# ScalarE step order in the attention and router pipeline: the token-norm rstd stage and the placement of the gate exponentials

A Trainium2 kernel in raw Bass, reviewed for correctness before it was run.

## The reference

~~~python
import numpy as np
import jax
import jax.numpy as jnp
def _softmax(x, axis=-1):
    return jax.nn.softmax(x, axis=axis)
def _gelu(x):
    return jax.nn.gelu(x, approximate=True)
def _silu(x):
    return jax.nn.silu(x)
def _sigmoid(x):
    return jax.nn.sigmoid(x)
def _layernorm(x, axis=-1, eps=1e-05):
    m = jnp.mean(x, axis=axis, keepdims=True)
    v = jnp.var(x, axis=axis, keepdims=True)
    return (x - m) / jnp.sqrt(v + eps)
def _scatter_add(tgt, idx, src, axis=0):
    return tgt.at[idx].add(src)
def _segment_sum(src, seg, n):
    return jax.ops.segment_sum(src, seg, n)
kernel_name = 'mk_metaformer_d1_conv_nchw512_r4_29a44b'
def setup_inputs(seed: int=0):
    np.random.seed(seed)
    _w = jnp.asarray
    def _rec_inputs():
        import jax
        import jax.numpy as jnp
        _gk = jax.random.key(seed)
        x = -0.0003482 + 1 * jax.random.normal(jax.random.fold_in(_gk, 1), (4, 128, 24, 24), jnp.float32)
        return x
    x = _rec_inputs()
    def _L0_conv_setup():
        import jax, jax.numpy as jnp
        import numpy as np
        HEADS = 8
        DIM = 128
        SCALE = (DIM // HEADS) ** (-0.5)
        key = jax.random.key(seed)
        k1, k2, k3, k4 = jax.random.split(key, 4)
        B, C, H, W = (4, DIM, 24, 24)
        x = jax.random.normal(k1, (B, C, H, W), dtype=jnp.float32)
        w_qkv = jax.random.normal(k2, (3 * DIM, DIM), dtype=jnp.float32) * DIM ** (-0.5)
        w_out = jax.random.normal(k3, (DIM, DIM), dtype=jnp.float32) * DIM ** (-0.5)
        b_out = jax.random.normal(k4, (DIM,), dtype=jnp.float32) * 0.01
        return {'x': x, 'w_qkv': w_qkv, 'w_out': w_out, 'b_out': b_out}
    _L0_conv_all = _L0_conv_setup()
    _L0_conv_in = {k: v for k, v in _L0_conv_all.items() if k in ('w_qkv', 'w_out', 'b_out')}
    del _L0_conv_all
    def _L0_ffn_setup():
        import jax, jax.numpy as jnp
        import numpy as np
        K = 2
        key = jax.random.key(seed)
        k1, k2, k3, k4 = jax.random.split(key, 4)
        B, L, D, H, E = (8, 256, 128, 256, 16)
        x = jax.random.normal(k1, (B, L, D), dtype=jnp.float32)
        W_gate = jax.random.normal(k2, (D, E), dtype=jnp.float32) * 0.02
        W1 = jax.random.normal(k3, (E, D, H), dtype=jnp.float32) * 0.02
        W2 = jax.random.normal(k4, (E, H, D), dtype=jnp.float32) * 0.02
        return {'x': x, 'W_gate': W_gate, 'W1': W1, 'W2': W2}
    _L0_ffn_all = _L0_ffn_setup()
    _L0_ffn_in = {k: v for k, v in _L0_ffn_all.items() if k in ('W_gate', 'W1', 'W2')}
    del _L0_ffn_all
    return {'x': x, 'L0_conv_w_qkv': _L0_conv_in['w_qkv'], 'L0_conv_w_out': _L0_conv_in['w_out'], 'L0_conv_b_out': _L0_conv_in['b_out'], 'L0_ffn_W_gate': _L0_ffn_in['W_gate'], 'L0_ffn_W1': _L0_ffn_in['W1'], 'L0_ffn_W2': _L0_ffn_in['W2']}
def reference(x, L0_conv_w_qkv, L0_conv_w_out, L0_conv_b_out, L0_ffn_W_gate, L0_ffn_W1, L0_ffn_W2):
    import jax
    import jax.numpy as jnp
    def _L0_conv_ref(x, w_qkv, w_out, b_out):
        import jax, jax.numpy as jnp
        import numpy as np
        HEADS = 8
        DIM = 128
        SCALE = (DIM // HEADS) ** (-0.5)
        b, c, h, w = x.shape
        heads = HEADS
        d = c // heads
        qkv = jnp.einsum('bchw,oc->bohw', x, w_qkv)
        qkv = qkv.reshape(b, 3, heads, d, h, w)
        qkv = jnp.transpose(qkv, (1, 0, 2, 4, 5, 3))
        q, k, v = (qkv[0], qkv[1], qkv[2])
        dots = jnp.einsum('bhxid,bhxjd->bhxij', q, k) * SCALE
        attn = jax.nn.softmax(dots, axis=-1)
        out = jnp.einsum('bhxij,bhxjd->bhxid', attn, v)
        out = jnp.transpose(out, (0, 1, 4, 2, 3)).reshape(b, heads * d, h, w)
        out = jnp.einsum('bchw,oc->bohw', out, w_out) + b_out[None, :, None, None]
        return out
    def _L0_ffn_ref(x, W_gate, W1, W2):
        import jax, jax.numpy as jnp
        import numpy as np
        K = 2
        B, L, D = x.shape
        E = W_gate.shape[1]
        xf = x.reshape(-1, D)
        T = xf.shape[0]
        probs = jax.nn.softmax(xf @ W_gate, axis=-1)
        top_g, top_i = jax.lax.top_k(probs, K)
        gates = jnp.zeros((T, E), dtype=x.dtype).at[jnp.arange(T)[:, None], top_i].set(top_g)
        def step(y, params):
            W1e, W2e, ge = params
            h = jax.nn.gelu(xf @ W1e, approximate=False)
            return (y + ge[:, None] * (h @ W2e), None)
        y0 = jnp.zeros((T, D), dtype=x.dtype)
        y, _ = jax.lax.scan(step, y0, (W1, W2, gates.T))
        return y.reshape(B, L, D)
    def _gn(v, G=32, eps=1e-05):
        B_, C_, H_, W_ = v.shape
        g = v.reshape(B_, G, C_ // G, H_, W_)
        m = jnp.mean(g, axis=(2, 3, 4), keepdims=True)
        s = jnp.var(g, axis=(2, 3, 4), keepdims=True)
        return ((g - m) / jnp.sqrt(s + eps)).reshape(v.shape)
    def _ln_c(v, eps=1e-06):
        m = jnp.mean(v, axis=1, keepdims=True)
        s = jnp.var(v, axis=1, keepdims=True)
        return (v - m) / jnp.sqrt(s + eps)
    def _ln_t(v, eps=1e-05):
        m = jnp.mean(v, axis=-1, keepdims=True)
        s = jnp.var(v, axis=-1, keepdims=True)
        return (v - m) / jnp.sqrt(s + eps)
    def _to_tokens(v):
        B_, C_, H_, W_ = v.shape
        return v.reshape(B_, C_, H_ * W_).transpose(0, 2, 1)
    def _from_tokens(t, like):
        B_, C_, H_, W_ = like.shape
        return t.transpose(0, 2, 1).reshape(B_, C_, H_, W_)
    x = x + _L0_conv_ref(_ln_c(x), L0_conv_w_qkv, L0_conv_w_out, L0_conv_b_out)
    t = _to_tokens(x)
    t = t + _L0_ffn_ref(_ln_t(t), L0_ffn_W_gate, L0_ffn_W1, L0_ffn_W2)
    x = _from_tokens(t, x)
    return x
_drawn_inputs = setup_inputs
def setup_inputs(seed=0):
    import zlib
    import numpy as np
    out = dict(_drawn_inputs(seed))
    spreads = {}
    factors = {'L0_conv_b_out': 5.786, 'L0_ffn_W_gate': 8.0, 'L0_ffn_W1': 8.0, 'L0_ffn_W2': 8.0}
    for name, (base, spread) in spreads.items():
        noise = np.random.default_rng([zlib.crc32(name.encode()), seed]).standard_normal(out[name].shape)
        drawn = base * np.exp(spread * noise) if base else spread * noise
        out[name] = jnp.asarray(drawn.astype(out[name].dtype))
    for name, factor in factors.items():
        out[name] = (out[name] * factor).astype(out[name].dtype)
    return out
~~~

## The kernel before

This version passed the check below.

Parts that the change does not touch are left out, as marked.

~~~python
from contextlib import ExitStack
import numpy as np
import concourse.bass as bass
from concourse import mybir
F32 = mybir.dt.float32
BF16 = mybir.dt.bfloat16
I32 = mybir.dt.int32
U32 = mybir.dt.uint32
ALU = mybir.AluOpType
ACT = mybir.ActivationFunctionType
AX = mybir.AxisListType
P = 128
B, C, H, W = 4, 128, 24, 24
HEADS = 8
HD = C // HEADS
SCALE = HD ** -0.5
E = 16
HID = 256
NHALF = HID // P
EPS_C = 1e-6
EPS_T = 1e-5
TOK = B * H * W
RG = 4
WP = 32
GT = RG * W
NG = 3
CT = NG * GT
CR = NG * RG
NCH = TOK // CT
HF = 2
HQ = HEADS // HF
NP = HEADS // 2
TOPK = 2
TS = 128
CAP = TOK + TS
RW = C + 4
ID, GATE = C, C + 1
NT = (TOPK * TOK + E * (TS - 1)) // TS + 1
XB = 8
WB = 4
HEAD = NT % XB
LOOPS = NT // XB - 1
YROWS = TOPK * TOK
WARM = 10
KEEP = 3
IN_RANGE = "clamped where the tile table is worked out"
SKIP = 8192
def build(nc, x, w_qkv, w_out, b_out, w_gate, w1, w2, out):
    x_v = x.rearrange("b c h w -> c b (h w)")
    out_v = out.rearrange("b c h w -> c b (h w)")
    slots = nc.dram_tensor("slots", (E * CAP, RW), F32, kind="Internal").ap()
    y_rows = nc.dram_tensor("y_rows", (YROWS, C), F32, kind="Internal").ap()
    ctx = ExitStack()
    with ctx:
        def sb(name, shape, dt=F32):
            return ctx.enter_context(nc.sbuf_tensor(name, shape, dt))
        def sem(name):
            return ctx.enter_context(nc.semaphore(name))
# ... lines 59 to 153 left out
        NY = TOK // P
        FB = 4
        YB = [(m, min(m + FB, NY)) for m in range(0, NY, FB)]
# ... lines 157 to 159 left out
        ps = ctx.enter_context(nc.psum_tensor("ps", [P, 8 * 512], F32))
# ... lines 161 to 163 left out
        TL = ps[0:GT, TR_B * 512:TR_B * 512 + NG * (C + E)]
        POS = ps[0:GT, POS_B * 512:POS_B * 512 + NG * E]
        CNT = ps[0:P, POS_B * 512 + 64:POS_B * 512 + 64 + E]
        TAB = ps[0:P, POS_B * 512 + 128:POS_B * 512 + 128 + 3 * NT]
# ... lines 168 to 239 left out
        NCST = 12
        CREDIT = 1
        TPI = 2
        def has(k):
            return not isinstance(k, int) or 0 <= k < NCH
        def steps(eng, step):
            for n in range(-3, 1):
                step(n, n % 2)
            with eng.Fori(0, (NCH - 4) // 2) as i:
                for j in (1, 2):
                    step(i * 2 + j, j % 2)
            for n in range(NCH - 3, NCH + 1):
                step(n, n % 2)
        def tiles(eng, step, last=NT):
            for j in range(HEAD):
                step(0, j)
            with eng.Fori(0, LOOPS) as i:
                for j in range(HEAD, HEAD + XB):
                    step(i, j)
            for t in range(HEAD + LOOPS * XB, last):
                step(0, t)
        def used(i, j):
            return i * 16 + 16 * (j // XB + 1)
        block = ctx.enter_context(nc.Block())
        @block.sync
        def _(sp):
            sp.dma_start(wqkv_sb[:, :, :], w_qkv.rearrange("(a o) c -> o a c", a=3)).then_inc(s_win, 16)
            sp.dma_start(x_sb[:, 0:TOK // B], x_v[:, 0, :]).then_inc(s_xin[0], 16)
            sp.dma_start(x_sb[:, TOK // B:].rearrange("c (b n) -> c b n", b=B - 1),
                         x_v[:, 1:, :]).then_inc(s_xin[1], 16)
            sp.wait_ge(s_cstv, 2)
            sp.dma_start(slots.rearrange("(e p) w -> p e w", e=E)[0:TS, :, :],
                         pad_rows[:, :].unsqueeze(1).broadcast_to([P, E, RW])).then_inc(s_pre, 16)
            sp.wait_ge(s_xin[1], 16)
            sp.dma_start(w_sb[:, :, 0:HID], w1.rearrange("e d h -> d e h")).then_inc(s_wl, 16)
            for f in range(NHALF):
                sp.dma_start(w_sb[:, :, HID + f * C:HID + (f + 1) * C],
                             w2[:, f * P:(f + 1) * P, :].rearrange("e p d -> p e d")).then_inc(s_wl, 16)
            sp.sem_inc(s_free, TPI)
            with sp.Fori(0, NCH // TPI) as i:
                for c in range(TPI):
                    sp.wait_ge(s_scat[c], i * (16 * TOPK * NG) + 16 * TOPK * NG)
                    sp.sem_inc(s_free, 1)
            sp.wait_ge(s_tab, 1)
            sp.wait_ge(s_pre, 16)
            sp.wait_ge(s_scat[0], 16 * TOPK * NG * NCH // 2)
            sp.wait_ge(s_scat[1], 16 * TOPK * NG * NCH // 2)
            def load(off, i, j):
                sp.dma_start(xs[j % XB][:, :], slots[bass.DynSlice(off, TS), :]).then_inc(s_ld[j % XB], 16)
            def offsets(t, n):
                return nc.values_load_multi_w_load_instructions(
                    rowoff[0:1, bass.ds(t, n)], engines=(sp.engine,), min_val=0, max_val=E * CAP - TS,
                    skip_runtime_bounds_check_because=IN_RANGE)[1]
            for j0 in range(0, XB, 4):
                for j, off in enumerate(offsets(j0, 4)):
                    load(off, 0, j0 + j)
            def reload(i, j, off):
                t = i * XB + j
                sp.wait_ge(s_trx, t + 1)
                sp.wait_ge(s_ret, t + 1)
                load(off, i, j)
            for j, off in enumerate(offsets(XB, HEAD)):
                reload(0, j, off)
            with sp.Fori(0, LOOPS) as i:
                for j, off in enumerate(offsets(i * XB + HEAD + XB, XB)):
                    reload(i, HEAD + j, off)
            for b in range(XB):
                sp.wait_ge(s_ysc[b], 16 * len(range(b, NT, XB)))
            y_v = y_rows.rearrange("(k n p) d -> p k n d", k=TOPK, p=P)
            for b, (n0, n1) in enumerate(YB):
                for k in range(TOPK):
                    sp.dma_start(yk[:, k, n0 * C:n1 * C].rearrange("p (n d) -> p n d", d=C),
                                 y_v[:, k, n0:n1, :]).then_inc(s_yk[b], 16)
            for b in range(B):
                sp.wait_ge(s_fin, -(-(b + 1) * (TOK // B) // (FB * P)))
                sp.dma_start(out_v[:, b, :], fin[:, b * (TOK // B):(b + 1) * (TOK // B)]).then_inc(s_out, 16)
            sp.wait_ge(s_out, 16 * B)
        @block.gpsimd
        def _(pool):
            g = nc.gpsimd
            for free in (s_ids, s_tcp):
                pool.sem_inc(free, CREDIT)
            g.memset(chunk_step[:, :, :], float(CT))
            g.memset(ident[:, :], 0.0).then_inc(s_cst, 1)
            g.memset(tri[:, :], 0.0).then_inc(s_cst, 1)
            g.memset(hmask[:, :], 1.0).then_inc(s_cst, 1)
            pool.wait_ge(s_cst, 3)
            g.affine_select(out=ident[:, :], in_=ident[:, :], compare_op=ALU.not_equal, fill=1.0,
                            base=0, pattern=[[-1, P]], channel_multiplier=1).then_inc(s_cst, 1)
            g.affine_select(out=tri[:, :], in_=tri[:, :], compare_op=ALU.is_ge, fill=1.0,
                            base=0, pattern=[[-1, GT]], channel_multiplier=1).then_inc(s_cst, 1)
            g.affine_select(out=hmask[:, :], in_=hmask[:, :], compare_op=ALU.is_ge, fill=0.0,
                            base=0, pattern=[[-HD, HEADS]], channel_multiplier=1).then_inc(s_cst, 1)
            pool.wait_ge(s_cst, 6)
            g.affine_select(out=hmask[:, :], in_=hmask[:, :], compare_op=ALU.is_ge, fill=0.0,
                            base=HD - 1, pattern=[[HD, HEADS]], channel_multiplier=-1).then_inc(s_cst, 1)
            exact = dict(allow_small_or_imprecise_dtypes=True)
            g.iota(iota_e[:, :], pattern=[[1, E]], base=0, channel_multiplier=0, **exact).then_inc(s_cst, 1)
            g.iota(ebase[:, :], pattern=[[CAP, E]], base=0, channel_multiplier=0, **exact).then_inc(s_cst, 1)
            g.iota(ids[:, :, :], pattern=[[TOK, TOPK], [GT, NG]], base=0, channel_multiplier=1,
                   **exact).then_inc(s_cst, 1)
            g.iota(iota_s[:, :], pattern=[[0, 1]], base=0, channel_multiplier=TS, **exact).then_inc(s_cst, 1)
            g.iota(iota_p[:, :], pattern=[[0, 1]], base=0, channel_multiplier=1, **exact).then_inc(s_cst, 1)
            pool.wait_ge(s_pre, 16)
            def step(n, c):
                if has(n):
                    pool.wait_ge(s_t, n + 1)
                    pool.sem_inc(s_carrier, 1)
                    g.tensor_copy(t_sb[:, bass.ds(n * CT, CT)], tc[c][:, :]).then_inc(s_tcp, 1)
                m, o = n - 1, 1 - c
                if has(m):
                    pool.wait_ge(s_rows, m + 1)
                    pool.sem_inc(s_carrier, 1)
                    g.tensor_copy(rows[o][:, 1, :, 0:C], rows[o][:, 0, :, 0:C]).then_inc(s_rows2, 1)
                    pool.wait_ge(s_rows2, m + 1)
                    pool.wait_ge(s_meta, m + 1)
                    g.tensor_tensor(ids[:, :, :], ids[:, :, :], chunk_step[:, :, :], ALU.add).then_inc(s_ids, 1)
                    for k in range(TOPK):
                        for gr in range(NG):
                            g.indirect_dma_start(
                                out=slots[:, :],
                                out_offset=bass.IndirectOffsetOnAxis(
                                    ap=dest[o][:, k * NG + gr:k * NG + gr + 1], axis=0),
                                in_=rows[o][:, k, gr, :], in_offset=None).then_inc(s_scat[o], 16)
            steps(pool, step)
            def scatter_outputs(i, j):
                b = j % XB
                pool.wait_ge(s_y, i * XB + j + 1)
                pool.sem_inc(s_carrier, 1)
                g.indirect_dma_start(
                    out=y_rows[:, :], out_offset=bass.IndirectOffsetOnAxis(ap=ret[b][:, 0:1], axis=0),
                    in_=y_sb[b][:, :], in_offset=None,
                    bounds_check=YROWS - 1, oob_is_err=False).then_inc(s_ysc[b], 16)
            tiles(pool, scatter_outputs)
        @block.scalar
        def _(act):
            a = nc.scalar
            act.dma_start(wout_sb[:, :], w_out).then_inc(s_win, 16)
            act.dma_start(wg[:, :], w_gate).then_inc(s_win, 16)
            act.dma_start(bo[:, :], b_out.rearrange("(c a) -> c a", a=1)).then_inc(s_win, 16)
            act.preload_act_table_set("natural_log_exp_and_others")
            act.wait_ge(s_cst, NCST)
            act.wait_ge(s_wtp, 1)
            a.activation(wT[:, :, :], bank(1).rearrange("p (a c) -> p a c", a=4), ACT.Copy).then_inc(s_wt, 1)
            act.wait_ge(s_wtp, 2)
            a.activation(wgc[:, :], bank(0, E), ACT.Copy).then_inc(s_wt, 1)
            def squares(k, c):
                act.wait_ge(s_xc, k + 1)
                a.activation(sq[c][:, :], bank(XC_Q, CT), ACT.Square).then_inc(s_sq, 1)
            def channel_rstd(k):
                act.wait_ge(s_var, k + 1)
                if not isinstance(k, int) or k > 0:
                    act.wait_ge(s_xn, k)
                a.activation(lnv[:, :], bank(VAR_K, CT), ACT.Ln, bias=eps_c[:, 0:1]).then_inc(s_lnv, 1)
                act.wait_ge(s_lnv, k + 1)
                a.activation(rstd[:, :], lnv[:, :], ACT.Exp, scale=-0.5).then_inc(s_rs, 1)
            def queries(k, c):
                act.wait_ge(s_qp, k + 1)
                a.activation(qs[c][:, :].rearrange("p (a w) -> p a w", w=WP)[:, :, 0:W],
                             bank(XC_Q, CT).rearrange("p (a w) -> p a w", w=W), ACT.Copy).then_inc(s_q, 1)
            def masked_keys(k, c):
                act.wait_ge(s_kp, k + 1)
                for hq in range(HQ):
                    last = a.activation(km[c][:, hq, :], bank(VAR_K, CT), ACT.Identity,
                                        bias=zero_c[:, 0:1], scale=kmask[:, hq:hq + 1])
                last.then_inc(s_km, 1)
            def values(k, c):
                act.wait_ge(s_vp, k + 1)
                a.activation(vs[c][:, :], bank(V_B, NG * C), ACT.Copy).then_inc(s_vs, 1)
            def exps(k, c):
                act.wait_ge(s_sub, k + 1)
                a.activation(ex[c][:, :, 0:W], es[c][:, :, :], ACT.Exp).then_inc(s_e, 1)
            def first_heads(n, c):
                act.wait_ge(s_av, n + 1)
                a.activation(av0[:, :].rearrange("p (r n) -> p r n", r=RG), av_view[:, :, 0, :], ACT.Identity,
                             bias=zero_c[:, 0:1], scale=pmask[:, 0:1]).then_inc(s_av0, 1)
            def token_rows(n):
                act.wait_ge(s_lg, n + 1)
                if not isinstance(n, int) or n > 0:
                    act.wait_ge(s_rows, n)
                a.activation(tl_sb[:, :], TL, ACT.Copy).then_inc(s_tl, 1)
            def token_rstd(m):
                act.wait_ge(s_bmv, m + 1)
                a.activation(lnv2[:, :], bmv[:, :, 1], ACT.Ln, bias=eps_t[0:GT, 0:1]).then_inc(s_lnv2, 1)
                act.wait_ge(s_lnv2, m + 1)
                a.activation(rstd2[:, :], lnv2[:, :], ACT.Exp, scale=-0.5).then_inc(s_rs2, 1)
            def normed_rows(m, c):
                act.wait_ge(s_st, m + 1)
                act.wait_ge(s_free, m + 1)
                for gr in range(NG):
                    last = a.activation(rows[c][:, 0, gr, 0:C], tl_sb[:, gr * (C + E):gr * (C + E) + C],
                                        ACT.Identity, bias=nmr[:, gr:gr + 1], scale=rstd2[:, gr:gr + 1])
                last.then_inc(s_rows, 1)
            def gate_exps(m):
                act.wait_ge(s_m0, m + 1)
                for gr in range(NG):
                    a.activation(junk[:, gr, :], lg[:, gr, :], ACT.Exp, bias=nm0[:, gr:gr + 1],
                                 accum_out=esum[:, gr:gr + 1])
                a.activation(e2[:, :], dm[:, :], ACT.Exp).then_inc(s_gx, 1)
            def step(n, c):
                o = 1 - c
                if has(n - 1):
                    token_rstd(n - 1)
                if has(n + 3):
                    squares(n + 3, o)
                if has(n + 1):
                    exps(n + 1, o)
                if has(n + 3):
                    channel_rstd(n + 3)
                if has(n):
                    first_heads(n, c)
                if has(n + 3):
                    queries(n + 3, o)
                if has(n - 1):
                    normed_rows(n - 1, o)
                if has(n + 3):
                    masked_keys(n + 3, o)
                if has(n + 2):
                    values(n + 2, c)
                if has(n):
                    token_rows(n)
                if has(n - 1):
                    gate_exps(n - 1)
            act.wait_ge(s_cstv, 2)
            steps(act, step)
            def take_xT(i, j):
                act.wait_ge(s_trx, i * XB + j + 1)
                a.activation(xT[j % 2][:, :], bank(j % 2, TS), ACT.Copy).then_inc(s_xT, 1)
            def gelu(i, j):
                act.wait_ge(s_h, i * XB + j + 1)
                a.activation(hT[j % 2][:, :, :].rearrange("p f s -> p (f s)"), bank(2 + j % 2, HID),
                             ACT.Gelu).then_inc(s_g, 1)
            def tile(i, j):
                last = isinstance(i, int)
                if not last or j + 2 < NT:
                    take_xT(i, j + 2)
                if not last or j + 1 < NT:
                    gelu(i, j + 1)
            take_xT(0, 0)
            take_xT(0, 1)
            gelu(0, 0)
            tiles(act, tile)
        @block.vector
        def _(dve):
            v = nc.vector
            for free in (s_pb, s_macc):
                dve.sem_inc(free, CREDIT)
            v.memset(zero_c[:, :], 0.0)
            v.memset(eps_c[:, :], EPS_C)
            v.memset(eps_t[:, :], EPS_T)
            v.memset(zeros[:, :], 0.0)
            v.memset(pad_rows[:, :], 0.0).then_inc(s_cstv, 1)
            dve.wait_ge(s_cstv, 1)
            v.memset(pad_rows[:, ID:ID + 1].bitcast(I32), SKIP)
            v.memset(avg[:, :], 1.0 / C)
            dve.wait_ge(s_cst, 7)
            for f in range(HF):
                v.tensor_scalar(hscale[:, f, :], hmask[:, f * HQ:(f + 1) * HQ], SCALE, None,
                                ALU.mult).then_inc(s_masks, 1)
            v.tensor_reduce(pmask[:, :], hmask[:, :].rearrange("c (p a) -> c a p", a=2), AX.X,
                            ALU.add).then_inc(s_masks, 1)
            dve.wait_ge(s_masks, 3)
            v.tensor_tensor(kmask[:, :], hscale[:, 0, :], hscale[:, 1, :], ALU.add)
            v.tensor_scalar(cmat[:, :], ident[:, :], -1.0 / C, None, ALU.add).then_inc(s_cstv, 1)
            v.memset(ones[:, :], 1.0)
            v.memset(one_e[:, :], 1.0)
            v.memset(macc[:, :], 0.0)
            v.memset(maccb[:, :], 0.0)
            v.memset(facts[:, :, 0:1], 0.0)
            for c in range(2):
                v.memset(xn[c][:, :].rearrange("p (a w) -> p a w", w=WP)[:, :, W:], 0.0)
                v.memset(qs[c][:, :].rearrange("p (a w) -> p a w", w=WP)[:, :, W:], 0.0)
                v.memset(ex[c][:, :, W:], 0.0)
                v.memset(rows[c][:, :, :, C:], 0.0)
            dve.wait_ge(s_cst, NCST)
            def layer_norm(k, c):
                dve.wait_ge(s_rs, k + 1)
                v.tensor_tensor(xn[c][:, :].rearrange("p (a w) -> p a w", w=WP)[:, :, 0:W],
                                bank(XC_Q, CT).rearrange("p (a w) -> p a w", w=W),
                                rstd[:, :].rearrange("p (a w) -> p a w", w=W), ALU.mult).then_inc(s_xn, 1)
            NS = HF * NG * HQ
            def row_max(k, c):
                dve.wait_ge(s_s, k + 1)
                v.tensor_reduce(mx[:, :].rearrange("p (f a) -> p f a", f=HF), s_view, AX.X,
                                ALU.max).then_inc(s_mx, 1)
                dve.wait_ge(s_mx, k + 1)
                v.tensor_tensor(es[c][:, :, :].rearrange("p (f a) j -> p f a j", f=HF), s_view,
                                mx[:, :].rearrange("p (f a) -> p f a", f=HF).unsqueeze(3)
                                .broadcast_to([P, HF, NG * HQ, W]), ALU.subtract).then_inc(s_sub, 1)
            def row_sum(k, c):
                dve.wait_ge(s_e, k + 1)
                v.tensor_reduce(den[:, :], ex[c][:, :, 0:W], AX.X, ALU.add).then_inc(s_den, 1)
                dve.wait_ge(s_den, k + 1)
                v.reciprocal(rden[:, :], den[:, :]).then_inc(s_rden, 1)
            def normalise(k, c):
                dve.wait_ge(s_rden, k + 1)
                v.tensor_tensor(ex[c][:, :, 0:W], ex[c][:, :, 0:W],
                                rden[:, :].unsqueeze(2).broadcast_to([P, NS, W]), ALU.mult).then_inc(s_nrm, 1)
            def turn(k, c):
                dve.wait_ge(s_nrm, k + 1)
                v.transpose(exT[c][:, :, :].rearrange("p a w -> p (a w)"),
                            ex[c][:, :, :].rearrange("p a w -> p (a w)")).then_inc(s_et, 1)
            def attn_out(n, c):
                dve.wait_ge(s_av0, n + 1)
                v.scalar_tensor_tensor(o_sb[c][:, :].rearrange("p (r n) -> p r n", r=RG), av_view[:, :, 1, :],
                                       pmask[:, 1:2], av0[:, :].rearrange("p (r n) -> p r n", r=RG),
                                       ALU.mult, ALU.add).then_inc(s_o, 1)
            def residual(n, c):
                dve.wait_ge(s_pj, n + 1)
                if not isinstance(n, int) or n >= 2:
                    dve.wait_ge(s_tcp, n - 1 + CREDIT)
                v.scalar_tensor_tensor(tc[c][:, :], bank(PJ_B, CT), bo[:, 0:1], x_sb[:, bass.ds(n * CT, CT)],
                                       ALU.add, ALU.add).then_inc(s_t, 1)
            def token_stats(m):
                dve.wait_ge(s_tl, m + 1)
                for gr in range(NG):
                    last = v.bn_stats(bst[:, gr, :], tl_sb[:, gr * (C + E):gr * (C + E) + C])
                last.then_inc(s_bst, 1)
                dve.wait_ge(s_win, 64)
                dve.wait_ge(s_bst, m + 1)
                for gr in range(NG):
                    last = v.bn_aggr(bmv[:, gr, :], bst[:, gr, :])
                last.then_inc(s_bmv, 1)
            def mean_term(m):
                dve.wait_ge(s_bmv, m + 1)
                dve.wait_ge(s_rs2, m + 1)
                v.scalar_tensor_tensor(nmr[:, :], bmv[:, :, 0], -1.0, rstd2[:, :], ALU.mult,
                                       ALU.mult).then_inc(s_st, 1)
            def logits(m):
                v.tensor_tensor(lg[:, :, :], tl_sb[:, :].rearrange("p (g e) -> p g e", g=NG)[:, :, C:],
                                rstd2[:, :].unsqueeze(2).broadcast_to([GT, NG, E]), ALU.mult).then_inc(s_lgs, 1)
            def top2(m):
                dve.wait_ge(s_win, 64)
                dve.wait_ge(s_lgs, m + 1)
                for gr in range(NG):
                    last = v.max(m8[:, gr, :], lg[:, gr, :])
                last.then_inc(s_m8, 1)
                dve.wait_ge(s_win, 64)
                dve.wait_ge(s_m8, m + 1)
                for gr in range(NG):
                    last = v.max_index(i8[:, gr, :], m8[:, gr, :], lg[:, gr, :])
                last.then_inc(s_i8, 1)
                v.tensor_tensor(dm[:, :], m8[:, :, 1], m8[:, :, 0], ALU.subtract)
                v.tensor_scalar(nm0[:, :], m8[:, :, 0], -1.0, None, ALU.mult).then_inc(s_m0, 1)
                dve.wait_ge(s_i8, m + 1)
                v.tensor_copy(idx[:, :, :], i8[:, :, 0:TOPK].rearrange("p g k -> p k g")).then_inc(s_idx, 1)
                dve.wait_ge(s_idx, m + 1)
                v.tensor_tensor(oh[:, :, :].rearrange("p k (g e) -> p (k g) e", e=E),
                                iota_e[0:GT, :].unsqueeze(1).broadcast_to([GT, TOPK * NG, E]),
                                idx[:, :, :].rearrange("p k g -> p (k g)").unsqueeze(2)
                                .broadcast_to([GT, TOPK * NG, E]), ALU.is_equal).then_inc(s_oh, 1)
                dve.wait_ge(s_oh, m + 1)
                v.tensor_tensor(mt[:, :, :].rearrange("p g e -> p (g e)"), oh[:, 0, :], oh[:, 1, :],
                                ALU.add).then_inc(s_mt, 1)
            def slot_rows(m, c):
                dve.wait_ge(s_mt, m + 1)
                v.tensor_reduce(msum[:, :], mt[:, :, :].rearrange("p g e -> p e g"), AX.X,
                                ALU.add).then_inc(s_ms, 1)
                dve.wait_ge(s_pos, m + 1)
                v.tensor_tensor(posb[:, :].rearrange("p (g e) -> p g e", g=NG),
                                POS.rearrange("p (g e) -> p g e", g=NG),
                                ebase[0:GT, :].unsqueeze(1).broadcast_to([GT, NG, E]), ALU.add).then_inc(s_pb, 1)
                dve.wait_ge(s_ms, m + 1)
                v.tensor_tensor(macc[:, :], macc[:, :], msum[:, :], ALU.add).then_inc(s_ma, 1)
                dve.wait_ge(s_pb, m + 1 + CREDIT)
                v.tensor_tensor(prod[:, :, :], oh[:, :, :], posb[:, :].unsqueeze(1)
                                .broadcast_to([GT, TOPK, NG * E]), ALU.mult).then_inc(s_pr, 1)
                dve.wait_ge(s_ma, m + 1)
                v.tensor_copy(maccb[:, :], macc[:, :]).then_inc(s_macc, 1)
                dve.wait_ge(s_pr, m + 1)
                v.tensor_reduce(destf[:, :], prod[:, :, :].rearrange("p k (g e) -> p (k g) e", e=E), AX.X,
                                ALU.add).then_inc(s_df, 1)
                dve.wait_ge(s_gx, m + 1)
                v.reciprocal(rg[:, :], esum[:, :]).then_inc(s_rg, 1)
                dve.wait_ge(s_free, m + 1)
                dve.wait_ge(s_df, m + 1)
                v.tensor_copy(dest[c][:, :], destf[:, :])
                dve.wait_ge(s_ids, m + CREDIT)
                v.tensor_copy(rows[c][:, :, :, ID].bitcast(U32), ids[:, :, :])
                dve.wait_ge(s_rg, m + 1)
                v.tensor_copy(rows[c][:, 0, :, GATE], rg[:, :])
                v.tensor_tensor(rows[c][:, 1, :, GATE], rg[:, :], e2[:, :], ALU.mult).then_inc(s_meta, 1)
            def step(n, c):
                o = 1 - c
                if has(n - 1):
                    token_stats(n - 1)
                if has(n + 1):
                    row_max(n + 1, o)
                if has(n - 1):
                    mean_term(n - 1)
                if has(n - 1):
                    logits(n - 1)
                if has(n + 3):
                    layer_norm(n + 3, o)
                if has(n + 1):
                    row_sum(n + 1, o)
                if has(n):
                    attn_out(n, c)
                if has(n + 1):
                    normalise(n + 1, o)
                if has(n):
                    residual(n, c)
                if has(n - 1):
                    top2(n - 1)
                if has(n + 1):
                    turn(n + 1, o)
                if has(n - 1):
                    slot_rows(n - 1, o)
            dve.wait_ge(s_win, 64)
            steps(dve, step)
            step_no = [0]
            def then(*steps_of_one_level):
                for ins in steps_of_one_level:
                    ins.then_inc(s_v, 1)
                    step_no[0] += 1
                dve.wait_ge(s_v, step_no[0])
            dve.wait_ge(s_cnt, 1)
            then(v.tensor_copy(cnt[:, :], CNT),
                 v.tensor_scalar(nt_i[:, :], CNT, float(TS - 1), None, ALU.add))
            then(v.tensor_scalar(nt_i[:, :], nt_i[:, :], TS.bit_length() - 1, None, ALU.logical_shift_right))
            then(v.tensor_copy(nt_f[:, :], nt_i[:, :]))
            then(v.tensor_tensor_scan(ct_f[:, :], one_e[:, :], nt_f[:, :], 0.0, ALU.mult, ALU.add))
            past = facts[:, 0, 1:]
# ... lines 663 to 908 left out
_INS = ["x", "L0_conv_w_qkv", "L0_conv_w_out", "L0_conv_b_out", "L0_ffn_W_gate", "L0_ffn_W1", "L0_ffn_W2"]
def kernel(**inputs):
# ... lines 911 to 914 left out
    for name in _INS:
        a = np.ascontiguousarray(inputs[name])
        arrays[f"in_{name}"] = a
        args.append(nc.dram_tensor(f"in_{name}", a.shape, mybir.dt.from_np(a.dtype), kind="ExternalInput").ap())
    out = nc.dram_tensor("out_x", (B, C, H, W), F32, kind="ExternalOutput").ap()
# ... lines 920 to 923 left out
~~~

## The change

The change reorders the work that ScalarE issues in each pipelined chunk step. The token-layernorm rstd stage is issued at the head of the step, so that the mean term, logits and normalised rows can start early. The gate exponentials now follow the normalised rows directly, ahead of the masked keys, values and token rows, so that VectorE gets `esum` and `e2` sooner for `slot_rows`. The arithmetic stays as it was.

~~~diff
--- before.py
+++ after.py
@@ -439,8 +439,10 @@
             def step(n, c):
                 o = 1 - c
                 if has(n - 1):
                     token_rstd(n - 1)
+                if has(n - 1):
+                    token_rstd(n - 1)
                 if has(n + 3):
                     squares(n + 3, o)
                 if has(n + 1):
                     exps(n + 1, o)
@@ -451,16 +453,16 @@
                 if has(n + 3):
                     queries(n + 3, o)
                 if has(n - 1):
                     normed_rows(n - 1, o)
+                if has(n - 1):
+                    gate_exps(n - 1)
                 if has(n + 3):
                     masked_keys(n + 3, o)
                 if has(n + 2):
                     values(n + 2, c)
                 if has(n):
                     token_rows(n)
-                if has(n - 1):
-                    gate_exps(n - 1)
             act.wait_ge(s_cstv, 2)
             steps(act, step)
             def take_xT(i, j):
                 act.wait_ge(s_trx, i * XB + j + 1)
~~~

## The check

The check is the build for the chip, then a run in the instruction-level simulator with its race detector on. The run must end, and the outputs must be finite and agree with the reference within bounds. The ways it can end:

A. it passes
B. a data race: two accesses to the same memory (SBUF, PSUM or DRAM) that nothing orders, a PSUM bank conflict among them
C. a semaphore race: a wait that different increments can meet, or an increment or clear that is not ordered with a wait and can change what the wait sees
D. deadlock or hang: instructions wait on each other for ever, whether the build finds the cycle, the simulator stops, or the run times out
E. NaN or inf turns up in an output or on the way
F. wrong values: finite, but they differ from the reference by more than the check allows
G. a read of memory that was never written or still holds another tile's data, or an access out of bounds
H. the build refuses the kernel: no space, an operand or instruction that the hardware rules do not allow, or a check of the builder such as low-precision accumulation
I. the chip stops the program with an error

## The review, before the run

**Trips.** TOK is 2304 and CT is 288, so NCH is 8. `steps` runs n = -3..0 unrolled, n = 1..4 in the Fori, then n = 5..8 unrolled. `has(n - 1)` holds for n = 1..8, so m = 0..7. The changed step now calls `token_rstd(m)` twice for each m.

**`s_lnv2` and `lnv2` (ACT to ACT).** Each call does one `Ln ... .then_inc(s_lnv2, 1)`, then `act.wait_ge(s_lnv2, m + 1)`, then an Exp that reads `lnv2`.
- With one call per m, the value before the Ln is m, so the wait really covers that Ln.
- With two calls, the value is 2m before the first Ln and 2m+1 before the second.
- At m = 0 the first call is sound. The second call waits for 1, which the first Ln already gave, so its Exp reads `lnv2` while nothing orders the second Ln's write before it.
- From m = 1 on, 2m ≥ m+1, so both waits are already met and neither Exp is ordered after its own Ln.

Program order on one engine does not close this. The Trainium skill (VectorE: DVE Perf Modes) reports stale same-engine reads with no semaphore between, a ScalarE accumulator case included. The kernel itself places a wait here for that reason. The second Ln also overwrites `lnv2` with no wait after the first Exp's read.

**`s_rs2` and `rstd2` (ACT to DVE).** The Exp increments `s_rs2`, and `mean_term(m)` waits `dve.wait_ge(s_rs2, m + 1)`. `logits(m)` relies on the same wait.
- At m = 0, DVE is released by the first Exp. It then reads `rstd2` in `scalar_tensor_tensor` and in the `lg` multiply while the second Exp writes the same bytes. No wait separates them.
- At m = 1, `s_rs2` is already 2 once trip 0 ends, and DVE wants 2. It may read `rstd2` before either Exp of trip 1.
- The total is 16 increments against a highest wait of 8.
- `normed_rows(m)` reads `rstd2` after `s_st`, which descends only from the Exp that released DVE, so `s_st` does not cover the second Exp either.

That the second Exp would write the same numbers does not order the accesses.

**`bmv`.** Both Ln calls wait `s_bmv >= m+1`. The next `bn_aggr` follows `s_tl` of a later `token_rows` on ACT, after both Ln reads. Safe.

**Moved `gate_exps`.** It waits `s_m0 >= m+1`, set in `top2` after `lg`, `dm` and `nm0` on DVE.
- `esum` and `e2` are read in `slot_rows` after `s_gx`. They are rewritten only after the next `s_m0`, which DVE issues after that `slot_rows`. Safe.
- `lg` is rewritten by `logits(m+1)`, after DVE waited `s_gx >= m+1`. Safe.
- `tl_sb`: `token_rows(n)` still waits `s_lg` and `s_rows`. Safe.
- Functions on this path remain Ln, Exp, Copy, Identity and Square, in the order of one preloaded set. No numeric change.

**Deadlock by the move.** `gate_exps(n-1)` needs `top2(n-1)`, which follows `residual(n)` on DVE, which needs `s_pj`. ACT now holds back `masked_keys(n+3)`, `values(n+2)` and `token_rows(n)` until then. This closes a cycle only if TensorE waits for `s_km` of n+3 or `s_vs` of n+2 before projecting chunk n. The TensorE code and bank map are left out, so this stays open. Projection n itself needs `o_sb` of n, which comes from `first_heads(n)`, and ACT issues that earlier. Even if a cycle existed, the unordered accesses of `token_rstd(0)` come earlier in the same step, n = 1.

**Semaphore race.** Increments of `s_lnv2` and `s_rs2` all come from ACT in order, and every wait is `wait_ge` on a rising count. The counts are wrong for their meaning, but no two unordered sources compete. The damage is in the data.

**Shapes and space.** No new tile, dtype or operand form appears, so there is no new ground for a build refusal. `lnv2` and `rstd2` are already written when an early wait passes at m ≥ 1, so stale values are likelier than NaN.

**Least trust:** the doubled `token_rstd(n - 1)`, with `lnv2` and `rstd2` behind counts that run at twice the waits.

Chances: A 2%, B 86%, C 4%, D 5%, E 0.5%, F 1.5%, G 0.5%, H 0.4%, I 0.1%.

Forecast: B

## The result

The version failed with a data race.

~~~text
RaceCondition: Single-core race (core 0)
WRITE(lnv2) without proper synchronization with prior op READ(lnv2) which is Activation instruction #46, but this WRITE is only synchronized with Activation instructions through #45.
Prior Instruction I-736 : ACT Activation wait:S[s_lnv2]>=R[Activation_tmp_731] out=[dt.float32@rstd2_set:[[3, 96], [1, 3]]] in=[dt.float32@lnv2_set:[[3, 96], [1, 3]], 0, -0.5, 0] func=ActivationFunctionType.Exp  update:S[s_rs2]++1
Current Instruction I-738 : ACT Activation wait:S[s_bmv]>=R[Activation_tmp_731] out=[dt.float32@lnv2_set:[[3, 96], [1, 3]]] in=[dt.float32@bmv_set+1:[[6, 96], [2, 3]], dt.float32@eps_t_set:[[1, 96], [1, 1]], 1, 0] func=ActivationFunctionType.Ln  update:S[s_lnv2]++1
~~~

## The repair

A later version passed the same check. Against the failing version:

~~~diff
--- before.py
+++ after.py
@@ -434,20 +434,18 @@
                 act.wait_ge(s_m0, m + 1)
                 for gr in range(NG):
                     a.activation(junk[:, gr, :], lg[:, gr, :], ACT.Exp, bias=nm0[:, gr:gr + 1],
                                  accum_out=esum[:, gr:gr + 1])
                 a.activation(e2[:, :], dm[:, :], ACT.Exp).then_inc(s_gx, 1)
             def step(n, c):
                 o = 1 - c
                 if has(n - 1):
                     token_rstd(n - 1)
-                if has(n - 1):
-                    token_rstd(n - 1)
                 if has(n + 3):
                     squares(n + 3, o)
                 if has(n + 1):
                     exps(n + 1, o)
                 if has(n + 3):
                     channel_rstd(n + 3)
                 if has(n):
                     first_heads(n, c)
                 if has(n + 3):
~~~

## Why

**The fault.** The new step holds two identical pairs of lines, `if has(n - 1):` and `token_rstd(n - 1)`. Each call issues an Ln that writes `lnv2` and increments `s_lnv2`, waits `act.wait_ge(s_lnv2, m + 1)`, and issues an Exp that reads `lnv2` and increments `s_rs2`. The waits in `token_rstd` assume one call per m.

**The reported pair.** I-736 is an Exp reading `lnv2` and incrementing `s_rs2`. I-738 is an Ln writing `lnv2`, with a wait on `s_bmv`. Both waits use the same register, `Activation_tmp_731`, so both stand for the same m + 1. They are therefore the first call's Exp and the second call's Ln in one step.

The order is:
1. The first Ln waits for `s_bmv`, writes `lnv2` and raises `s_lnv2`.
2. The first Exp waits for that count and reads `lnv2`.
3. The second Ln waits only for `s_bmv >= m + 1`, which the first Ln has already met, and writes `lnv2` again.

Nothing makes step 3 wait for the Exp of step 2. The message puts the read at #46 and the ordering "through #45", one instruction short. If #45 is the first Ln, this fits m = 0. Only there does `s_lnv2 >= m + 1` vouch for the Ln just issued. The first `token_rstd` of the program is also m = 0, at n = 1, the first step of the Fori, which agrees with a wait value held in a register.

**Why one call was ordered.** In the version before, no wait on ACT names the last Exp's count, `s_rs2`, ahead of the next Ln. Two paths go through VectorE. `mean_term(m)` waits `s_rs2 >= m + 1`, which is the Exp of m, and raises `s_st`, for which `normed_rows(m)` waits on ACT ahead of the next Ln. `token_stats(m + 1)` comes later on VectorE and raises `s_bmv`, and the Ln of m + 1 waits for that too. A second Ln issued right behind the first Exp, with the same `s_bmv` threshold, falls outside both paths.

**What else the duplicate breaks.** Before trip m, `s_lnv2` and `s_rs2` stand at 2m, while the waits ask for m + 1. From m = 1 on, 2m ≥ m + 1, so the Exp no longer waits for its own Ln, and VectorE may pass `s_rs2` before `rstd2` is rewritten. At m = 0 VectorE may read `rstd2` while the second Exp writes it. The run reported one pair only, so these others follow from the code and were not reported.

**The repair.** It deletes one of the two calls and nothing else. That removes the second writer of `lnv2` and `rstd2`, and it restores one increment per m, so `s_lnv2 >= m + 1` and `s_rs2 >= m + 1` again name the instruction they were written for. It cures the fault and does not merely quiet the checker.

The other half of the change, `gate_exps` moved up behind `normed_rows`, stays in the repaired version, which passed. The move therefore had no part in the race and does not deadlock here.

**Not settled.** The evidence does not show what the checker counts to reach #46. Nor does it show whether the wrong counts would have changed the output in a run without the detector.

## On a chip

The reported pair alone would probably do no harm, since by the code the second Ln writes the same values from the same `bmv`. The doubled counts could do harm from m = 1 on: an Exp may read the previous chunk's `lnv2`, or VectorE the previous chunk's `rstd2`, giving wrong norms with no error. This rests on the counts in the code and on the Trainium skill's page "VectorE: DVE Perf Modes", which reports stale same-engine reads without a semaphore; the kernel was not run on a chip.

## The review in hindsight

The review chose the right letter and named the right lines. The deciding step was to ask what each `wait_ge` counts once `token_rstd` runs twice per m: "With two calls, the value is 2m before the first Ln and 2m+1 before the second."

The pair that the tool reported stands there in one sentence: "The second Ln also overwrites `lnv2` with no wait after the first Exp's read." It was given as an afterthought to the Ln-to-Exp reads, although at m = 0 it is the first conflict in code order. The review also did not say what orders a single Ln after the previous Exp, for instance the paths from `s_rs2` through `mean_term` to `s_st`, and on through `token_stats` to `s_bmv`. Tracing that would have shown at once why a repeated `s_bmv` threshold gives no order.

It left a possible cycle from the moved `gate_exps` open because the TensorE code is left out. The repaired version keeps the move and passes, so that suspicion is closed. Its point that identical values do not order the accesses was correct.

## What to carry to other kernels

When a change makes a stage run more often per trip, recount every semaphore the stage increments against every wait on it. A threshold of m + 1 means "this trip's instruction" on every trip only if the count starts at zero and each trip adds one. Check also the writes into a single-buffered tile: the order against the last reader may run through another engine, and repeating a wait on the same value adds no order. A repeated stage's write that nothing orders is still a race to the detector, even if it writes the same numbers.
